# A change to a kernel

A Trainium2 kernel in Tile for eight cores. Each change is traced through the code before it is run; then its result is given, and at the end why.

## The inputs

From the reference program:

~~~python
kernel_name = 'mk_adaln_ffn_d1_seqx_r2_c54201'
_drawn_inputs = setup_float32
def setup_float32(seed: int=0):
    np.random.seed(seed)
    _w = jnp.asarray
    def _rec_inputs():
        import jax
        import jax.numpy as jnp
        _rk = jax.random.key(0)
        x = -0.000125 + 0.9999 * jax.random.normal(jax.random.fold_in(_rk, 1), (8, 512, 1024), jnp.float32)
        _lenS = 512 - jax.random.randint(jax.random.fold_in(_rk, 7), (8,), 0, max(1, 512 // 4) + 1, jnp.int32)
        _lenS2 = 512 - jax.random.randint(jax.random.fold_in(_rk, 8), (8,), 0, max(1, 512 // 4) + 1, jnp.int32)
        cond_2048 = 0.000782532 + 0.100527 * jax.random.normal(jax.random.fold_in(_rk, 11), (8, 1024), jnp.float32)
        return (x, cond_2048)
    x, cond_2048 = _rec_inputs()
    def _L0_cond_setup():
        import jax, jax.numpy as jnp
        import numpy as np
        key = jax.random.key(0)
        k1, k2, k3 = jax.random.split(key, 3)
        B, L, D, K = (4, 2048, 1024, 4)
        x = jax.random.normal(k1, (B, L, D), dtype=jnp.float32)
        w = jax.random.normal(k2, (K, 1, D), dtype=jnp.float32) * 0.1
        b = jax.random.normal(k3, (D,), dtype=jnp.float32) * 0.1
        return {'x': x, 'w': w, 'b': b}
    _L0_cond_all = _L0_cond_setup()
    _L0_cond_in = {k: v for k, v in _L0_cond_all.items() if k in ('b',)}
    del _L0_cond_all
    def _L0_ffn_setup():
        import jax, jax.numpy as jnp
        import numpy as np
        B, S, H, E = (2, 2048, 1024, 8)
        key = jax.random.key(0)
        k1, k2, k3 = jax.random.split(key, 3)
        x = jax.random.normal(k1, (B, S, H), dtype=jnp.float32)
        w_router = jax.random.normal(k2, (E, H), dtype=jnp.float32) * (1.0 / np.sqrt(H))
        w_experts = jax.random.normal(k3, (E, H, H), dtype=jnp.float32) * (1.0 / np.sqrt(H))
        return {'x': x, 'w_router': w_router, 'w_experts': w_experts}
    _L0_ffn_all = _L0_ffn_setup()
    _L0_ffn_in = {k: v for k, v in _L0_ffn_all.items() if k in ('w_router', 'w_experts')}
    del _L0_ffn_all
    return {'x': x, 'cond_2048': cond_2048, 'L0_cond_b': _L0_cond_in['b'], 'L0_ffn_w_router': _L0_ffn_in['w_router'], 'L0_ffn_w_experts': _L0_ffn_in['w_experts']}
def setup_float32(seed=0):
    import zlib
    import numpy as np
    out = dict(_drawn_inputs(seed))
    spreads = {}
    factors = {}
    for name, (base, spread) in spreads.items():
        noise = np.random.default_rng([zlib.crc32(name.encode()), seed]).standard_normal(out[name].shape)
        drawn = base * np.exp(spread * noise) if base else spread * noise
        out[name] = jnp.asarray(drawn.astype(out[name].dtype))
    for name, factor in factors.items():
        out[name] = (out[name] * factor).astype(out[name].dtype)
    return out
def setup_inputs():
    return {k: jnp.asarray(v).astype(jnp.bfloat16) for k, v in setup_float32(0).items()}
~~~

## The kernel

This version passes the check below. Parts that the changes do not touch are left out, as marked.

~~~python
from concourse import mybir
import concourse.bass as bass
import numpy as np
import ml_dtypes
from concourse.libnrt import PhysicalAddress, logical_to_physical_core_id
from concourse.kernels.custom_comms.operand import get_peer_info
bf = mybir.dt.bfloat16
f32 = mybir.dt.float32
i32 = mybir.dt.int32
ALU = mybir.AluOpType
AX = mybir.AxisListType
ALL = [list(range(8))]
NQ, S = 2, 3
ROW = 1026
# ... lines 15 to 20 left out
    return i.peer_pid, i.peer_routing_id, i.peer_dma_mask
def kernel(tc, ins, outs):
    nc = tc.nc
    x = ins["x"][:].flatten_outer_dims()
    w = ins["cond_2048"][:]
    b = ins["L0_cond_b"][:]
    wr = ins["L0_ffn_w_router"][:]
    W = ins["L0_ffn_w_experts"][:].flatten_outer_dims()
    out = outs[0][:].flatten_outer_dims()
    V, A, T, G = nc.vector, nc.scalar, nc.tensor, nc.gpsimd
    bfc = np.zeros((128, 640), dtype=ml_dtypes.bfloat16)
    bfc[:, 0:128] = np.eye(128)
    bfc[:, 128:256] = 1.0
    bfc[:, 256:384] = np.triu(np.ones((128, 128)), 1) - 1.0
    bfc[:, 384:512] = np.arange(128)[None, :]
    bfc[:, 512:576] = np.tile(np.eye(64), (2, 1))
    for j in range(2):
        o = 576 + 16 * j
        for pr in range(4):
            bfc[2 * pr + 1 - j, o + pr] = 1.0
        for e in range(8):
            bfc[8 + e, o + 4 + e] = 1.0
        if j == 0:
            bfc[16, o + 12] = 1.0
    bfc_d = nc.inline_tensor(bfc)
    fc = np.zeros((128, 336), dtype=np.float32)
    fc[:, 0:8] = 8 - np.arange(8)
    fc[:, 8:16] = 1.0
    fc[:, 16:24] = 0.0
    fc[:, 24:32] = np.arange(8)
    fc[:, 32:40] = 128.0 * S
    fc[:, 32] = 128.0 * (S - 1)
    fc[:, 40:48] = 128.0
    fc[:, 40] = 0.0
    fc[:, 48:48 + S] = 128.0 * np.arange(S)
    fc[:, 48] = -1.0
    fc[:, 52:52 + S] = 128.0 * (np.arange(S) - 1)
    fc[:, 56] = np.arange(128) + 1
    fc[:, 57:65] = np.arange(8)
    fc[:, 65] = 7 * S
    fc[:, 66:73] = np.arange(7) * S + 2
    for r in range(8):
        for q in range(NQ):
            for ch in range(2):
                o = 80 + 32 * ch + 2 * (r * NQ + q)
                fc[:, o] = 128.0 * (r * 4 + ch * NQ + q)
                fc[:, o + 1] = 128.0 * (r * NQ + q)
    fc[:, 144:272] = 1.0
    fc[:, 144:272:16] = 0.0
    fc[:, 272:304] = 1.0
    fc_d = nc.inline_tensor(fc)
    pc = np.zeros((8, 16), dtype=np.float32)
    pc[:, 0:8] = np.eye(8)
    pc[:, 8:8 + S] = (8 - np.arange(8))[:, None] * 8192.0 + 128.0 * np.arange(S)[None, :]
    pc_d = nc.inline_tensor(pc)
    pid = nc.partition_id()
    pidg = G.partition_id()
    ET = mybir.EngineType
    from contextlib import ExitStack
    def some(gen, n):
        for _ in range(n):
            if next(gen, "end") == "end":
                return
            yield
    def run(*gens):
        gens = list(gens)
        while gens:
            for g in list(gens):
                if next(g, "end") == "end":
                    gens.remove(g)
    with ExitStack() as es:
        pool = es.enter_context(tc.sbuf_pool(name="sb", bufs=1))
        rot = es.enter_context(tc.sbuf_pool(name="rot", bufs=2))
        rg = es.enter_context(tc.sbuf_pool(name="rg", bufs=3))
        pp = es.enter_context(tc.psum_pool(name="ps", bufs=2))
        pt = es.enter_context(tc.psum_pool(name="pt", bufs=2))
        pl = es.enter_context(tc.psum_pool(name="pl", bufs=1))
# ... lines 98 to 111 stand in the diff
        for a in range(4):
            nc.sync.dma_start(out=xs[a][0][:], in_=x[bass.ds(pid * 512 + a * 128, 128), :])
            if a == 0:
                nc.sync.dma_start(out=xs[a][1][1:128, :], in_=x[bass.ds(pid * 512, 127), :])
            else:
                nc.sync.dma_start(out=xs[a][1][:], in_=x[bass.ds(pid * 512 + a * 128 - 1, 128), :])
        act0 = front.tile([128, 1], bf, name="act0")
        A.copy(act0[:], warm[:, 0:1])
        cf = pool.tile([128, 336], f32, name="cf")
        nc.scalar.dma_start(out=cf[:], in_=fc_d[:])
        desc, caps, wmask, sid, sid0, pcol = cf[:, 0:8], cf[:, 32:40], cf[:, 40:48], cf[:, 48:48 + S], cf[:, 52:52 + S], cf[:, 56:57]
        nidx, lsrc, smask, sones = cf[:, 57:65], cf[:, 65:73], cf[:, 144:272], cf[:, 272:304]
        cp = pool.tile([128, 16], f32, name="cp")
# ... lines 125 to 135 stand in the diff
        pw = pl.tile([128, 16, 16], f32, name="pm")
        for hg in range(16):
            for j in range(2):
                T.matmul(pw[64 * j:64 * j + 64, hg, 0:13], lhsT=wb[:, hg * 64:(hg + 1) * 64], rhs=cb[0:17, 576 + 16 * j:576 + 16 * j + 13],
                         start=True, stop=True)
        w2f = front.tile([128, 16, 13], f32, name="w2f")
# ... lines 142 to 158 stand in the diff
                for h in range(8):
                    for j in range(2):
# ... lines 161 to 172 stand in the diff
        def const_logits():
            pc_ = pl.tile([128, 8], f32, name="pm")
            for hg in range(16):
                T.matmul(pc_[:], lhsT=w2b[:, hg, 12:13].to_broadcast([128, 128]), rhs=w2b[:, hg, 4:12], start=(hg == 0), stop=(hg == 15))
            V.tensor_copy(cst[:], pc_[:])
# ... lines 178 to 184 stand in the diff
            mx = pool.tile([128, NQ], f32, name="mx%d" % ch)
            V.tensor_reduce(mx[:], ls[:], axis=AX.X, op=ALU.max)
            yield
            eq = pool.tile([128, NQ, 8], f32, name="eq%d" % ch)
            V.tensor_tensor(eq[:], ls[:], mx[:].unsqueeze(2).to_broadcast([128, NQ, 8]), op=ALU.is_equal)
            yield
            V.tensor_tensor(eq[:], eq[:], desc.unsqueeze(1).to_broadcast([128, NQ, 8]), op=ALU.mult)
            yield
            et = pool.tile([128, NQ], f32, name="et%d" % ch)
            V.tensor_reduce(et[:], eq[:], axis=AX.X, op=ALU.max)
            ets[ch] = et
            yield
        def send_e(ch):
            cc.remote_dma_broadcast_einops(E[ch][:], ets[ch][:], remote_sem=cc.sems[ch], repeat="R p f -> S p R f")
            cc.wait_inc(cc.sems[ch], 16, acquire=[E[ch][:]])
        def conv(a):
            py = pp.tile([128, 2, 512], f32, name="mm")
            pe = pl.tile([128, 4, 80], f32, name="lg")
            for hg in range(16):
                o = pe[:, hg - 12, :] if hg >= 12 else py[:, hg // 6, (hg % 6) * 80:(hg % 6) * 80 + 80]
# ... lines 205 to 218 stand in the diff
            return y
        def send_y(a, y):
            cc.remote_dma_broadcast_einops(y_all[a // NQ][:, a % NQ], y[:], remote_sem=cc.sems[2 + a], repeat="R p f -> S R p f")
        def wait_y(a):
            cc.wait_inc(cc.sems[2 + a], 16, acquire=[y_all[a // NQ][:, a % NQ]])
        J = 8 * NQ
        carry = pool.tile([128, 4], f32, name="carry")
        V.memset(carry[:, 0:2], -1.0)
        V.memset(carry[:, 2:3], 1.0)
        V.memset(carry[:, 3:4], 0.0)
        class Meta:
            def __init__(self, ch):
                self.ch, self.c = ch, 0
                self.OHR = pool.tile([128, J, 128], bf, name="OHR")
            def sm(self, n, dt=f32):
                self.c += 1
                return pool.tile([128] + (n if isinstance(n, list) else [n]), dt, name="m%d_%d" % (self.ch, self.c))
            def counts(self):
                sm = self.sm
                self.Ej = E[self.ch][:].rearrange("p r a -> p (r a)")
                self.OH = OH = sm([8, J], bf)
                V.tensor_tensor(OH[:], self.Ej.unsqueeze(1).to_broadcast([128, 8, J]), desc.unsqueeze(2).to_broadcast([128, 8, J]), op=ALU.is_equal)
                OHf = OH[:].rearrange("p e j -> p (e j)")
                self.pm = pm = pl.tile([128, 2, 8 * J], f32, name="pm")
                T.matmul(pm[:, 0], lhsT=ones, rhs=OHf, start=True, stop=True)
                T.matmul(pm[:, 1], lhsT=ltri, rhs=OHf, start=True, stop=True)
                self.inc = sm([8, J])
                V.tensor_tensor_scan(self.inc[:].rearrange("p e j -> p (e j)"), smask, pm[:, 0], 0.0, op0=ALU.mult, op1=ALU.add)
            def ranks(self):
                sm, OH = self.sm, self.OH
                rk = sm([8, J])
                rkf = rk[:].rearrange("p e j -> p (e j)")
                V.tensor_tensor(rkf, self.inc[:].rearrange("p e j -> p (e j)"), self.pm[:, 1], op=ALU.add)
                yield
                V.tensor_tensor(rkf, rkf, OH[:].rearrange("p e j -> p (e j)"), op=ALU.mult)
                yield
                rkt = sm(J, i32)
                V.tensor_reduce(rkt[:], rk[:].rearrange("p e j -> p j e"), axis=AX.X, op=ALU.max)
                yield
                ri, ki = sm(J, i32), sm(J, i32)
                V.tensor_scalar(out=ri[:], in0=rkt[:], scalar1=127, scalar2=None, op0=ALU.bitwise_and)
                V.tensor_scalar(out=ki[:], in0=rkt[:], scalar1=-128, scalar2=None, op0=ALU.bitwise_and)
                yield
                rb = sm(J, bf)
                V.tensor_copy(rb[:], ri[:])
                Kt = sm(J)
                V.scalar_tensor_tensor(Kt[:], in0=self.Ej, scalar=8192.0, in1=ki[:], op0=ALU.mult, op1=ALU.add)
                self.Kt = Kt
                yield
                OHR = self.OHR
                h = J // 2
                V.tensor_tensor(OHR[:, 0:h], rb[:, 0:h].unsqueeze(2).to_broadcast([128, h, 128]), iota.unsqueeze(1).to_broadcast([128, h, 128]), op=ALU.is_equal)
                self.match(0, 1, cp[:, 8:9])
                yield
                V.tensor_tensor(OHR[:, h:J], rb[:, h:J].unsqueeze(2).to_broadcast([128, h, 128]), iota.unsqueeze(1).to_broadcast([128, h, 128]), op=ALU.is_equal)
                yield
                self.invert(0, 1)
                yield
            def match(self, s0, s1, key):
                n = s1 - s0
                sm = self.sm
                Mt = sm([J, n])
                V.tensor_tensor(Mt[:], self.Kt[:].unsqueeze(2).to_broadcast([128, J, n]), key.unsqueeze(1).to_broadcast([128, J, n]), op=ALU.is_equal)
                R = sm([J, 2, n], bf)
                P = sm([J, n], bf)
                V.tensor_scalar(out=P[:], in0=Mt[:], scalar1=pcol, scalar2=None, op0=ALU.mult)
                o = 80 + 32 * self.ch
                V.tensor_tensor(R[:], Mt[:].unsqueeze(2).to_broadcast([128, J, 2, n]), cf[:, o:o + 2 * J].rearrange("p (j k) -> p j k", k=2).unsqueeze(3).to_broadcast([128, J, 2, n]), op=ALU.mult)
                self.RP = (R, P)
            def invert(self, s0, s1):
                n = s1 - s0
                R, P = self.RP
                inv = pl.tile([128, 2, n], f32, name="pm")
                invf = inv[:].rearrange("p k s -> p (k s)")
                for j in range(J):
                    T.matmul(invf, lhsT=self.OHR[:, j, :], rhs=R[:, j].rearrange("p k s -> p (k s)"), start=(j == 0), stop=False)
                    T.matmul(inv[:], lhsT=self.OHR[:, j, :], rhs=P[:, j].unsqueeze(1).to_broadcast([128, 2, n]), start=False, stop=(j == J - 1))
                gi = self.sm([2, n], i32)
                V.tensor_scalar(out=gi[:], in0=inv[:], scalar1=-1.0, scalar2=0.0, op0=ALU.add, op1=ALU.max)
                si = self.sm(n, i32)
                em = self.sm(n)
# ... lines 300 to 306 stand in the diff
                sm = self.sm
                self.gi = {}
                m = sm(8, i32)
                V.tensor_scalar(out=m[:], in0=self.inc[:, :, J - 1], scalar1=127.0, scalar2=None, op0=ALU.add)
                yield
                Tn = sm(8, i32)
                V.tensor_scalar(out=Tn[:], in0=m[:], scalar1=-128, scalar2=None, op0=ALU.bitwise_and)
                yield
                fx = sm([S + 1, 8])
                own = fx[:, S, :]
                V.tensor_tensor(own, Tn[:], caps, op=ALU.min)
                yield
                ov = sm(8)
                V.tensor_tensor(ov[:], Tn[:], own, op=ALU.subtract)
                fs = sm([S, 8])
                V.tensor_tensor(fs[:], sid.unsqueeze(2).to_broadcast([128, S, 8]), own.unsqueeze(1).to_broadcast([128, S, 8]), op=ALU.is_ge)
                yield
                oo = sm([2, 8])
                V.tensor_tensor_scan(oo[:, 1], sones[:, 0:8], ov[:], 0.0, op0=ALU.mult, op1=ALU.add)
                fw = sm([S, 8])
                V.tensor_tensor(fw[:], fs[:], wmask.unsqueeze(1).to_broadcast([128, S, 8]), op=ALU.mult)
                yield
                V.tensor_tensor(oo[:, 0], oo[:, 1], ov[:], op=ALU.subtract)
                fi = sm([S, 8])
                V.tensor_tensor_scan(fi[:].rearrange("p s d -> p (s d)"), sones[:, 0:8 * S], fw[:].rearrange("p s d -> p (s d)"), 0.0, op0=ALU.mult, op1=ALU.add)
                yield
                v3 = sm([3, 8])
                V.tensor_copy(v3[:], cf[:, 8:32].rearrange("p (k e) -> p k e", k=3))
                V.tensor_tensor(fx[:, 0:S, :], fi[:], fw[:], op=ALU.subtract)
                V.scalar_tensor_tensor(v3[:, 1], in0=desc, scalar=8192.0, in1=oo[:, 0], op0=ALU.mult, op1=ALU.subtract)
                fl = sm(1)
                V.tensor_tensor(fl[:], fi[:, S - 2, 7:8], fi[:, S - 1, 7:8], op=ALU.add)
                yield
                V.tensor_scalar(out=fx[:, S - 1, :], in0=fi[:, S - 1, :], scalar1=-1.0, scalar2=fl[:], op0=ALU.mult, op1=ALU.add)
                yield
                V.tensor_scalar(out=fx[:, 0:S, 0], in0=sid0, scalar1=fi[:, S - 1, 7:8], scalar2=None, op0=ALU.add)
                V.tensor_tensor(v3[:, 1], v3[:, 1], caps, op=ALU.add)
                yield
                self.fs, self.fx, self.ovt = fs, fx, oo[:, 1, 7:8]
                fm = sm([S + 1, 8])
                V.tensor_tensor(fm[:], fx[:], cp[:, 0:8].unsqueeze(1).to_broadcast([128, S + 1, 8]), op=ALU.mult)
                yield
                g = sm(S + 1)
                V.tensor_reduce(g[:], fm[:], axis=AX.X, op=ALU.add)
                yield
                fr = sm(S)
                V.tensor_scalar(out=fr[:], in0=sid, scalar1=g[:, S:S + 1], scalar2=None, op0=ALU.is_ge)
                M2 = sm([S, 2, 8])
                V.tensor_tensor(M2[:], g[:, 0:S].unsqueeze(2).unsqueeze(3).to_broadcast([128, S, 2, 8]), oo[:].unsqueeze(1).to_broadcast([128, S, 2, 8]), op=ALU.is_ge)
                yield
                M = sm([S, 8])
                V.tensor_tensor(M[:], M2[:, :, 0], M2[:, :, 1], op=ALU.subtract)
                ok = sm(S)
                V.tensor_tensor(ok[:], fr[:], cp[:, 8:8 + S], op=ALU.mult)
                yield
                V.tensor_tensor(M[:], M[:], fr[:].unsqueeze(2).to_broadcast([128, S, 8]), op=ALU.mult)
                V.tensor_tensor(ok[:], cp[:, 8:8 + S], ok[:], op=ALU.subtract)
                yield
                Q = sm([3, S, 8])
                V.tensor_tensor(Q[:], M[:].unsqueeze(1).to_broadcast([128, 3, S, 8]), v3[:].unsqueeze(2).to_broadcast([128, 3, S, 8]), op=ALU.mult)
                yield
                tri = sm([3, S])
                V.tensor_reduce(tri[:], Q[:], axis=AX.X, op=ALU.add)
                yield
                key = sm(S)
                V.tensor_tensor(key[:], g[:, 0:S], tri[:, 0], op=ALU.mult)
                V.tensor_tensor(ok[:], ok[:], tri[:, 1], op=ALU.add)
                yield
                V.tensor_tensor(key[:], key[:], ok[:], op=ALU.add)
                self.key, self.tri = key, tri
                yield
            def rows(self):
                self.match(1, S, self.key[:, 1:S])
                yield
                self.invert(1, S)
                yield
            def weights(self):
                sm, tri = self.sm, self.tri
                regs = sm(3 * S, i32)
                V.tensor_copy(regs[:, 2 * S:3 * S], tri[:, 2])
                self.regs = regs
                held, old = carry[:, 0:2], carry[:, 2:4]
                for s in range(1, S):
                    v, xe = tri[:, 0, s:s + 1], tri[:, 2, s:s + 1]
                    H = sm(2)
                    V.tensor_scalar(out=H[:], in0=held, scalar1=xe, scalar2=None, op0=ALU.is_equal)
                    d = sm(2)
                    V.tensor_scalar(out=d[:], in0=held, scalar1=xe, scalar2=None, op0=ALU.subtract)
                    yield
                    h = sm(1)
                    V.tensor_reduce(h[:], H[:], axis=AX.X, op=ALU.add)
                    yield
                    nh = sm(1)
                    V.tensor_scalar(out=nh[:], in0=h[:], scalar1=-1.0, scalar2=1.0, op0=ALU.mult, op1=ALU.add)
                    yield
                    V.scalar_tensor_tensor(H[:], in0=old, scalar=nh[:], in1=H[:], op0=ALU.mult, op1=ALU.add)
                    V.tensor_tensor(regs[:, S + s:S + s + 1], nh[:], v, op=ALU.mult)
                    yield
                    u = sm(2)
                    V.tensor_scalar(out=u[:], in0=H[:], scalar1=v, scalar2=None, op0=ALU.mult)
                    t = sm(2)
                    V.tensor_scalar(out=t[:], in0=H[:], scalar1=-1.0, scalar2=1.0, op0=ALU.mult, op1=ALU.add)
                    yield
                    V.tensor_tensor(d[:], d[:], u[:], op=ALU.mult)
                    V.tensor_tensor(t[:], t[:], old, op=ALU.subtract)
                    V.scalar_tensor_tensor(regs[:, s:s + 1], in0=u[:, 1:2], scalar=2.0, in1=u[:, 0:1], op0=ALU.mult, op1=ALU.add)
                    yield
                    V.tensor_tensor(held, held, d[:], op=ALU.subtract)
                    V.scalar_tensor_tensor(old, in0=t[:], scalar=v, in1=old, op0=ALU.mult, op1=ALU.add)
                    yield
            def listing(self):
                sm = self.sm
                f = sm(8)
                p8 = sm(8)
                V.tensor_copy(f[:], self.fs[:, S - 1, :])
                V.tensor_copy(p8[:], self.fx[:, S - 1, :])
                yield
                V.tensor_copy(f[:, 0:1], self.fs[:, S - 2, 0:1])
                V.tensor_copy(p8[:, 0:1], self.fx[:, S - 2, 0:1])
                yield
                v = sm(8)
                V.tensor_scalar(out=v[:], in0=p8[:], scalar1=self.ovt, scalar2=None, op0=ALU.is_ge)
                yield
                V.tensor_tensor(v[:], v[:], f[:], op=ALU.mult)
                yield
                V.tensor_scalar(out=v[:], in0=v[:], scalar1=-1.0, scalar2=1.0, op0=ALU.mult, op1=ALU.add)
                yield
                c = sm(8)
                V.tensor_tensor_scan(c[:], sones[:, 0:8], v[:], 0.0, op0=ALU.mult, op1=ALU.add)
                vs = sm(8)
                V.tensor_tensor(vs[:], v[:], lsrc, op=ALU.mult)
                yield
                q = sm([8, 8])
                V.tensor_tensor(p8[:], c[:], v[:], op=ALU.subtract)
                yield
                V.tensor_tensor(q[:], nidx.unsqueeze(2).to_broadcast([128, 8, 8]), p8[:].unsqueeze(1).to_broadcast([128, 8, 8]), op=ALU.is_equal)
                yield
                V.tensor_tensor(q[:], q[:], vs[:].unsqueeze(1).to_broadcast([128, 8, 8]), op=ALU.mult)
                yield
                l8 = sm(8)
                V.tensor_reduce(l8[:], q[:], axis=AX.X, op=ALU.add)
                yield
                li = sm(9, i32)
                V.tensor_copy(li[:, 0:8], l8[:])
                V.tensor_tensor(li[:, 8:9], c[:, 7:8], cp[:, 0:1], op=ALU.mult)
                self.li = li
                yield
            def load_regs(self):
# ... lines 455 to 462 stand in the diff
                G.indirect_dma_start(out=t[:], out_offset=None, in_=x, in_offset=bass.IndirectOffsetOnAxis(ap=m.gi[s][:, 0], axis=0))
                m.xg.append(t)
        def gather_y(m, ss):
            for s in ss:
                t = rg.tile([128, 1024], bf, name="yg")
                G.indirect_dma_start(out=t[:], out_offset=None, in_=y_all[m.ch][:].rearrange("r q p f -> (r q p) f"),
                                     in_offset=bass.IndirectOffsetOnAxis(ap=m.gi[s][:, 1], axis=0))
                m.yg.append(t)
        def fetch(m, s):
            e = nc.values_load(m.regs[0:1, 2 * S + s:2 * S + s + 1], engines=[ET.SP], min_val=0, max_val=7)
# ... lines 473 to 483 stand in the diff
                T.transpose(px[:, hk, :], m.yg[s][:, hk * 128:(hk + 1) * 128], ident)
            m.yT[s] = rot.tile([128, 8, 128], bf, name="yT")
            A.copy(m.yT[s][:], px[:])
        def slot_m(m, s):
            pm = m.pm_[s] = pp.tile([128, 1024], f32, name="mm")
            for f in range(2):
                fs = slice(f * 512, (f + 1) * 512)
                T.matmul(pm[:, fs], lhsT=ident, rhs=m.xg[s][:, fs], start=True, stop=False)
                for hk in range(8):
                    wt = WT[:, bass.ds(m.b[s], 1), hk, fs].rearrange("p a d -> p (a d)") if s else WT[:, 0, hk, fs]
                    T.matmul(pm[:, fs], lhsT=m.yT[s][:, hk, :], rhs=wt, start=False, stop=(hk == 7))
        def slot_e(m, s):
            rs = res[m.ch][:, s, :]
            for f in range(2):
                A.copy(rs[:, f * 512:(f + 1) * 512], m.pm_[s][:, f * 512:(f + 1) * 512])
        def send(cc, items, first):
            for arm in tc.SwitchCoreId([ET.Pool], n=128):
                r = arm.logical % 8
                base = arm.logical - r
                dst = _pa(base)
                if r == 0:
                    if first:
# ... lines 506 to 515 stand in the diff
                                      bounds_check=4095, oob_is_err=False)
            tc.add_to_no_dep_group("sc", ii.ins)
# ... lines 518 to 527 stand in the diff
                if n == 8:
# ... lines 529 to 565 stand in the diff
            run(rA)
            partial(2, p2)
            y2 = conv_e(2, p2)
# ... lines 569 to 617 stand in the diff
            run(mB.weights())
            mB.load_regs()
            slot_t(mA, 2)
            foreign(mA, 2)
            slot_m(mA, 2)
            slot_e(mA, 2)
# ... lines 624 to 648 stand in the diff
        scatter_list(mB)
~~~

## The check

Each version is built for the chip and then run in the instruction-level simulator with its race detector on. The run must end, and the outputs must be finite and agree with the reference within bounds. A version can fail by a data race, a semaphore race, a deadlock, NaN or inf, wrong values, a read of memory that it has not written, or a refusal by the build. The simulator fills memory that was never written with NaN and refuses most reads of bytes that still belong to an earlier tile. Tile gives a tile its slot at its first write; tiles of one tag take their slots in the order in which the code first writes them, while other ready work may be reordered; a deadlock over slots is found when the kernel is built.

## Change 1, to the kernel above

~~~diff
--- before.py
+++ after.py
@@ -98,14 +98,19 @@
         fes = es.enter_context(ExitStack())
         front = fes.enter_context(tc.sbuf_pool(name="front", bufs=1))
         es.enter_context(tc.manual_schedule(engines={ET.PE, ET.Activation, ET.DVE, ET.Pool, ET.SP}))
-        wb = front.tile([17, 1024], bf, name="wb")
+        WT = pool.tile([128, 3, 8, 1024], bf, name="WT")
+        wb = WT[0:17, 1, 0, :]
         cb = pool.tile([128, 640], bf, name="cb")
         nc.scalar.dma_start(out=wb[0:8, :], in_=w)
         nc.sync.dma_start(out=cb[:], in_=bfc_d[:])
         G.dma_start(out=wb[16:17, :], in_=b.unsqueeze(0))
         nc.scalar.dma_start(out=wb[8:16, :], in_=wr)
         ident, ones, ltri, iota, id64 = cb[:, 0:128], cb[:, 128:256], cb[:, 256:384], cb[:, 384:512], cb[:, 512:576]
-        xs = [[front.tile([128, 1024], bf, name="xs%d_%d" % (a, j)) for j in range(2)] for a in range(4)]
+        big = pool.tile([128, 7 * S + 1, 1024], bf, name="recv1")
+        flat = big[:].rearrange("p s f -> p (s f)")
+        xs = [[flat[:, 13408 + 1024 * (2 * a + j):13408 + 1024 * (2 * a + j + 1)] for j in range(2)] for a in range(4)]
+        x2 = flat[:, 0:8288].rearrange("p (h c) -> p h c", c=518)
+        G.memset(x2[:, :, 0:6], 0.0)
         warm = front.tile([128, 128], bf, name="warm")
         V.memset(warm[:], 0.0)
         V.memset(xs[0][1][0:1, :], 0.0)
@@ -125,11 +130,11 @@
         nc.scalar.dma_start(out=cp[:], in_=pc_d[bass.ds(pid, 1), :].to_broadcast([128, 16]))
         bb = front.tile([128, 1024], bf, name="bb")
         nc.scalar.dma_start(out=bb[:], in_=b.partition_broadcast(128))
-        Wn = pool.tile([128, 8, 1024], bf, name="Wn")
-        def load_w(eng, row, h):
-            eng.dma_start(out=Wn[:, 2 * h:2 * h + 2, :], in_=W[bass.ds(row * 1024 + h * 256, 256), :].rearrange("(a p) d -> p a d", p=128))
-        for h in range(2):
-            load_w(nc.sync, pid, h)
+        Wn = [pool.tile([128, 8, 1024], bf, name="Wn")] * 2
+        def load_w(eng, k, row, h):
+            eng.dma_start(out=Wn[k][:, 2 * h:2 * h + 2, :], in_=W[bass.ds(row * 1024 + h * 256, 256), :].rearrange("(a p) d -> p a d", p=128))
+        for h in range(4):
+            load_w(nc.sync, 0, pid, h)
         wm = pt.tile([128, 8, 128], bf, name="tp")
         for i in range(28):
             T.transpose(wm[:, 0, :], warm[:], warm[:])
@@ -142,17 +147,15 @@
         V.tensor_copy(w2f[:], pw[:, :, 0:13])
         w2b = front.tile([128, 16, 13], bf, name="w2b")
         V.tensor_copy(w2b[:], pw[:, :, 0:13])
-        D = front.tile([128, 16, 4, 80], bf, name="D")
-        Vf = front.tile([128, 16, 4, 8], f32, name="Vf")
-        G.tensor_tensor(Vf[:], w2f[:, :, 0:4].unsqueeze(3).to_broadcast([128, 16, 4, 8]),
+        D = flat[:, 8288:13408].rearrange("p (h k c) -> p h k c", k=4, c=80)
+        Vf = WT[:, 2, 0, :].bitcast(f32).rearrange("p (h k e) -> p h k e", k=4, e=8)
+        G.tensor_tensor(Vf, w2f[:, :, 0:4].unsqueeze(3).to_broadcast([128, 16, 4, 8]),
                         w2f[:, :, 4:12].unsqueeze(2).to_broadcast([128, 16, 4, 8]), op=ALU.mult)
-        G.tensor_copy(D[:, :, :, 64:72], Vf[:])
-        G.tensor_tensor(D[:, :, :, 72:80], Vf[:], D[:, :, :, 64:72], op=ALU.subtract)
+        G.tensor_copy(D[:, :, :, 64:72], Vf)
+        G.tensor_tensor(D[:, :, :, 72:80], Vf, D[:, :, :, 64:72], op=ALU.subtract)
         for q in range(4):
             (G if q == 3 else V).tensor_tensor(D[:, 4 * q:4 * q + 4, :, 0:64], id64.unsqueeze(1).unsqueeze(1).to_broadcast([128, 4, 4, 64]),
                                                w2b[:, 4 * q:4 * q + 4, 0:4].unsqueeze(3).to_broadcast([128, 4, 4, 64]), op=ALU.mult)
-        x2 = front.tile([128, 16, 518], bf, name="x2")
-        G.memset(x2[:, :, 0:6], 0.0)
         def put_x(a):
             for g in range(2):
                 px = pt.tile([128, 8, 128], bf, name="tp")
@@ -161,12 +164,11 @@
                         hg = g * 8 + h
                         T.transpose(px[64 * j:64 * j + 64, h, :], xs[a][j][:, hg * 64:(hg + 1) * 64], ident)
                 A.copy(x2[:, g * 8:g * 8 + 8, 6 + a * 128:6 + (a + 1) * 128], px[:])
-        WT = pool.tile([128, 3, 8, 1024], bf, name="WT")
-        def put_wt(buf, fks):
+        def put_wt(k, buf, fks):
             for fk in fks:
                 px = pt.tile([128, 8, 128], bf, name="tp")
                 for hk in range(8):
-                    T.transpose(px[:, hk, :], Wn[:, fk, hk * 128:(hk + 1) * 128], ident)
+                    T.transpose(px[:, hk, :], Wn[k][:, fk, hk * 128:(hk + 1) * 128], ident)
                 dst = WT[:, bass.ds(buf, 1), :, fk * 128:(fk + 1) * 128].rearrange("p a h f -> p (a h) f") if not isinstance(buf, int) else WT[:, buf, :, fk * 128:(fk + 1) * 128]
                 A.copy(dst, px[:])
         cst = pool.tile([128, 8], f32, name="cst")
@@ -178,7 +180,10 @@
         ets, parts = {}, [pool.tile([128, NQ, 3, 16], f32, name="parts%d" % ch) for ch in range(2)]
         def top(ch):
             ls = pool.tile([128, NQ, 8], f32, name="ls%d" % ch)
-            V.tensor_reduce(ls[:], parts[ch][:].rearrange("p q k (l e) -> p q e (k l)", l=2), axis=AX.X, op=ALU.add)
+            if ch == 0:
+                V.tensor_reduce(ls[:], lgs[:].rearrange("p q (l e) -> p q e l", l=2), axis=AX.X, op=ALU.add)
+            else:
+                V.tensor_reduce(ls[:], parts[1][:].rearrange("p q k (l e) -> p q e (k l)", l=2), axis=AX.X, op=ALU.add)
             yield
             V.tensor_tensor(ls[:], ls[:], cst[:].unsqueeze(1).to_broadcast([128, NQ, 8]), op=ALU.add)
             yield
@@ -205,14 +210,22 @@
                 for pr in range(4):
                     T.matmul(o, lhsT=x2[:, hg, a * 128 + 2 * pr:a * 128 + 2 * pr + 128], rhs=D[:, hg, pr, :], start=(pr == 0), stop=(pr == 3))
             return py[:, :, 0:480].rearrange("p b (g c) -> p b g c", c=80), pe
+        def logits(ch):
+            lg = pl.tile([128, NQ, 16], f32, name="lg")
+            for q in range(NQ):
+                for hg in range(16):
+                    for pr in range(4):
+                        o = (ch * NQ + q) * 128 + 2 * pr
+                        T.matmul(lg[:, q], lhsT=x2[:, hg, o:o + 128], rhs=D[:, hg, pr, 64:80], start=(hg == 0 and pr == 0), stop=(hg == 15 and pr == 3))
+            return lg
         def partial(a, pv):
             py, pe = pv
-            t = parts[a // NQ]
+            t = parts[1]
             V.tensor_reduce(t[:, a % NQ, 0:2, :], py[:, :, :, 64:80].rearrange("p b g k -> p b k g"), axis=AX.X, op=ALU.add)
             V.tensor_reduce(t[:, a % NQ, 2, :], pe[:, :, 64:80].rearrange("p g k -> p k g"), axis=AX.X, op=ALU.add)
         def conv_e(a, pv):
             py, pe = pv
-            y = xs[a][1]
+            y = xs[a][1] if a < 2 else res[1][:, a - 2, :]
             V.tensor_tensor(y[:, 768:1024].rearrange("p (g c) -> p g c", c=64), pe[:, :, 0:64], bb[:, 768:1024].rearrange("p (g c) -> p g c", c=64), op=ALU.add)
             V.tensor_tensor(y[:, 0:768].rearrange("p (b g c) -> p b g c", b=2, c=64), py[:, :, :, 0:64],
                             bb[:, 0:768].rearrange("p (b g c) -> p b g c", b=2, c=64), op=ALU.add)
@@ -300,7 +313,7 @@
                 V.tensor_scalar(out=em[:], in0=inv[:, 0], scalar1=0.0, scalar2=8192.0, op0=ALU.is_equal, op1=ALU.mult)
                 V.scalar_tensor_tensor(si[:], in0=inv[:, 0], scalar=-1.0, in1=em[:], op0=ALU.add, op1=ALU.add)
                 for s in range(s0, s1):
-                    V.tensor_copy(res[self.ch][:, s, 1024:1026].bitcast(i32), si[:, s - s0:s - s0 + 1])
+                    V.tensor_copy(resi[self.ch][:, s:s + 1], si[:, s - s0:s - s0 + 1])
                     self.gi[s] = gi[:, :, s - s0:s - s0 + 1]
             gi, si = None, None
             def slots(self):
@@ -455,8 +468,10 @@
                 self.b = [None] + [nc.values_load(self.regs[0:1, s:s + 1], engines=[ET.PE, ET.Activation], min_val=0, max_val=2) for s in range(1, S)]
         E = [pool.tile([128, 8, NQ], f32, name="E%d" % ch) for ch in range(2)]
         y_all = [nc.dram_tensor("y_all%d" % ch, [8, NQ, 128, 1024], bf) for ch in range(2)]
-        recv = [pool.tile([128, 7 * S + 1, ROW], bf, name="recv0")]
-        res = [pool.tile([128, S, ROW], bf, name="res0")]
+        recv = [pool.tile([128, 7 * S + 1, 1024], bf, name="recv0"), big]
+        recvi = pool.tile([128, 2, 7 * S + 1], i32, name="recvi")
+        resi = [pool.tile([128, S], i32, name="resi%d" % ch) for ch in range(2)]
+        res = [pool.tile([128, S, 1024], bf, name="res%d" % ch) for ch in range(2)]
         def gather_x(m, ss):
             for s in ss:
                 t = rg.tile([128, 1024], bf, name="xg")
@@ -473,11 +488,11 @@
             n = nc.values_load(m.regs[0:1, S + s:S + s + 1], engines=[ET.SP], min_val=0, max_val=1)
             with tc.If(n == 1):
                 for h in range(4):
-                    load_w(nc.sync, e, h)
+                    load_w(nc.sync, s % 2, e, h)
         def foreign(m, s):
             n = nc.values_load(m.regs[0:1, S + s:S + s + 1], engines=[ET.PE, ET.Activation], min_val=0, max_val=1)
             with tc.If(n == 1):
-                put_wt(m.b[s], range(8))
+                put_wt(s % 2, m.b[s], range(8))
         def slot_t(m, s):
             px = pt.tile([128, 8, 128], bf, name="tp")
             for hk in range(8):
@@ -506,10 +521,15 @@
                         cc.wait_entry_barrier(synchronizes=[])
                     tot = sum(bin(_peer(_pa(base + q), dst)[2]).count("1") for q in range(1, 8))
                     for ch, s, sem in items:
-                        cc.wait_inc(sem, tot, acquire=[recv[ch][:, s:7 * S:S, :]])
+                        acq = [recv[ch][:, s:7 * S:S, :]]
+                        if s == 0:
+                            acq.append(recvi[:, ch, 0:7 * S])
+                        cc.wait_inc(sem, tot * len(acq), acquire=acq)
                     continue
                 pnc, rid, mask = _peer(arm.pa, dst)
                 for ch, s, sem in items:
+                    if s == 0:
+                        cc.remote_dma(recvi[:, ch, (r - 1) * S:r * S], resi[ch][:], remote_sem=sem, pid=pnc, routing_id=rid, dma_engine_mask=mask)
                     cc.remote_dma(recv[ch][:, (r - 1) * S + s, :], res[ch][:, s, :], remote_sem=sem, pid=pnc, routing_id=rid, dma_engine_mask=mask)
         def put(src, idx):
             ii = G.indirect_dma_start(out=out, out_offset=bass.IndirectOffsetOnAxis(ap=idx, axis=0), in_=src, in_offset=None,
@@ -518,10 +538,15 @@
             tc.declare_no_dep(ii.ins, group="sc", reason="disjoint rows")
         def scatter(ch, s, rs):
             for r in rs:
-                src = recv[ch][:, (r - 1) * S + s, :] if r < 8 else res[ch][:, s, :]
-                put(src[:, 0:1024], src[:, 1024:1026].bitcast(i32))
+                k = (r - 1) * S + s
+                if r < 8:
+                    put(recv[ch][:, k, :], recvi[:, ch, k:k + 1])
+                else:
+                    put(res[ch][:, s, :], resi[ch][:, s:s + 1])
+        def keep(m):
+            V.tensor_copy(recv[m.ch][:, 7 * S, :], res[m.ch][:, 1, :])
+            V.tensor_copy(recvi[:, m.ch, 7 * S:7 * S + 1], resi[m.ch][:, 1:2])
         def scatter_list(m):
-            flat = recv[m.ch]
             lidx = pool.tile([128, 8], i32, name="lidx%d" % m.ch)
             cnt = nc.values_load(m.li[0:1, 8:9], engines=[ET.Pool, ET.Activation], min_val=0, max_val=8)
             def go(n):
@@ -529,37 +554,34 @@
                     return
                 with tc.If(cnt > n):
                     k = nc.values_load(m.li[0:1, n:n + 1], engines=[ET.Pool, ET.Activation], min_val=0, max_val=7 * S)
-                    src = flat[:, bass.ds(k, 1), :].rearrange("p a f -> p (a f)")
-                    st = rg.tile([128, 1024], bf, name="xg")
-                    A.copy(st[:], src[:, 0:1024])
-                    G.tensor_copy(lidx[:, n:n + 1], src[:, 1024:1026].bitcast(i32))
+                    st = rg.tile([128, 1024], bf, name="st")
+                    A.copy(st[:], recv[m.ch][:, bass.ds(k, 1), :].rearrange("p a f -> p (a f)"))
+                    G.tensor_copy(lidx[:, n:n + 1], recvi[:, m.ch, bass.ds(k, 1)])
                     put(st[:], lidx[:, n:n + 1])
                     go(n + 1)
             go(0)
-        with tc.collective(replica_groups=ALL, shared_outs=[E[0][:], E[1][:], y_all[0][:], y_all[1][:]], sems=6) as cc:
+        with tc.collective(replica_groups=ALL, shared_outs=[E[0][:], E[1][:], y_all[0][:], y_all[1][:], recv[0][:], recv[1][:], recvi[:]], sems=12) as cc:
             put_x(0)
             const_logits()
             put_x(1)
+            lgs = logits(0)
+            run(top(0))
+            send_e(0)
             p0 = conv(0)
-            partial(0, p0)
             y0 = conv_e(0, p0)
             send_y(0, y0)
             p1 = conv(1)
-            partial(1, p1)
-            run(top(0))
-            send_e(0)
             y1 = conv_e(1, p1)
             send_y(1, y1)
             put_x(2)
             put_x(3)
-            for h in range(2, 4):
-                load_w(nc.scalar, pid, h)
             mA, mB = Meta(0), Meta(1)
             for m in (mA, mB):
                 m.xg, m.yg, m.yT, m.pm_ = [], [], {}, {}
+            put_wt(0, 0, [0])
+            mA.counts()
             p2 = conv(2)
-            mA.counts()
-            put_wt(0, [0, 1])
+            put_wt(0, 0, [1, 2, 3])
             sA, sB = mA.slots(), mB.slots()
             rA = mA.ranks()
             run(some(rA, 8), some(sA, 10))
@@ -569,49 +591,46 @@
             p3 = conv(3)
             partial(3, p3)
             y3 = conv_e(3, p3)
-            put_wt(0, [2, 3])
             gather_x(mA, [0])
             wait_y(0)
             wait_y(1)
             gather_y(mA, [0])
+            send_y(2, y2)
             run(sA, top(1))
-            put_wt(0, [4, 5])
+            put_wt(0, 0, [4, 5])
             run(mA.rows())
             send_e(1)
-            send_y(2, y2)
             gather_x(mA, [1])
             gather_y(mA, [1])
             send_y(3, y3)
             gather_x(mA, [2])
             gather_y(mA, [2])
-            put_wt(0, [6, 7])
             slot_t(mA, 0)
+            put_wt(0, 0, [6, 7])
             slot_m(mA, 0)
             slot_e(mA, 0)
             run(mA.weights())
             mA.load_regs()
             fetch(mA, 1)
+            send(cc, [(0, 0, cc.sems[6])], True)
+            with tc.If(pidg == 0):
+                scatter(0, 0, range(1, 9))
             slot_t(mA, 1)
-            wait_y(2)
-            wait_y(3)
-        fes.close()
-        late = es.enter_context(tc.sbuf_pool(name="late", bufs=1))
-        recv.append(late.tile([128, 7 * S + 1, ROW], bf, name="recv1"))
-        res.append(late.tile([128, S, ROW], bf, name="res1"))
-        with tc.collective(replica_groups=ALL, shared_outs=[recv[0][:], recv[1][:]], sems=6) as cc:
             mB.counts()
             run(mB.ranks(), some(sB, 10))
             foreign(mA, 1)
             fetch(mA, 2)
             slot_m(mA, 1)
             slot_e(mA, 1)
+            wait_y(2)
+            wait_y(3)
             gather_x(mB, [0])
             gather_y(mB, [0])
-            send(cc, [(0, 0, cc.sems[0])], True)
-            with tc.If(pidg == 0):
-                scatter(0, 0, range(1, 9))
             run(sB)
             run(mB.rows())
+            send(cc, [(0, 1, cc.sems[7])], False)
+            with tc.If(pidg == 0):
+                scatter(0, 1, range(1, 8))
             slot_t(mB, 0)
             slot_m(mB, 0)
             slot_e(mB, 0)
@@ -624,25 +643,23 @@
             fetch(mB, 1)
             gather_x(mB, [1, 2])
             gather_y(mB, [1, 2])
-            send(cc, [(0, 1, cc.sems[1]), (1, 0, cc.sems[3])], False)
+            keep(mA)
+            run(mA.listing(), mB.listing())
+            send(cc, [(1, 0, cc.sems[9]), (0, 2, cc.sems[8])], False)
             with tc.If(pidg == 0):
-                scatter(0, 1, range(1, 8))
+                scatter(1, 0, range(1, 8))
+            scatter_list(mA)
             slot_t(mB, 1)
             foreign(mB, 1)
             fetch(mB, 2)
             slot_m(mB, 1)
             slot_e(mB, 1)
-            V.tensor_copy(recv[0][:, 7 * S, :], res[0][:, 1, :])
-            V.tensor_copy(recv[1][:, 7 * S, :], res[1][:, 1, :])
-            run(mA.listing(), mB.listing())
+            keep(mB)
             slot_t(mB, 2)
             foreign(mB, 2)
             slot_m(mB, 2)
             slot_e(mB, 2)
-            send(cc, [(0, 2, cc.sems[2]), (1, 1, cc.sems[4]), (1, 2, cc.sems[5])], False)
-        with tc.If(pidg == 0):
-            scatter(1, 0, range(1, 8))
-        scatter_list(mA)
+            send(cc, [(1, 1, cc.sems[10]), (1, 2, cc.sems[11])], False)
         with tc.If(pidg == 0):
             scatter(1, 1, range(1, 8))
             scatter(1, 0, [8])
~~~

### Trace

1. The diff, in order.
   - `wb` becomes `WT[0:17,1,0,:]`. `xs`, `x2` and `D` become ranges of `big`, which is later `recv[1]`.
   - `Wn` is one tile listed twice; all four quarters load on SP.
   - `Vf` becomes an f32 view of `WT[:,2,0,:]`.
   - `put_wt` and `load_w` gain `k`.
   - `top(0)` reads `lgs`; `logits` uses PSUM tag `lg`.
   - `y2`, `y3` go into `res[1]`.
   - Row indices move to `resi`/`recvi`, and rows shrink to 1024.
   - `send` adds one index DMA for s=0; `keep` is new; `st` is a new tag.
   - The two collectives merge into one with 12 semaphores, and the steps are reordered.

2. Do the ranges in `big` fit? `x2` needs 16*518 = 8288 elements, 0 to 8288. `D` needs 16*4*80 = 5120, 8288 to 13408. `xs` takes 8*1024 from 13408 to 21600. The tile has 22*1024 = 22528. Nothing overlaps. `Vf` needs 16*4*8 = 512 f32, exactly 2048 bytes of WT row (2,0). `wb` lies in buffer 1, disjoint from it. PE reads `wb` in the `pw` matmuls and GpSimd reads `Vf`, both long before `foreign` writes buffers 1 or 2. The GpSimd operands are all SBUF.

3. Does SBUF hold it? Growth is large, so bytes are added, padded to 32.
   - WT 49152, two receive tiles 90112, Wn 16384, OHR 4096, two `res` 12288: 172032.
   - rot 4096; rg with xg, yg, st three each 18432: 194560.
   - Front (act0 32, warm 256, bb 2048, w2f 832, w2b 416): 3584, giving 198144.
   - cb, cf, cp, cst, parts, carry, E, recvi, resi, lidx: 1280+1344+64+32+768+32+128+192+64+64 = 3968, giving 202112.
   - `top` tiles 2*192 = 384, giving 202496.
   - Per Meta: counts 768, ranks 800, match 480, invert 192, slots 1600, weights 448, listing 512 = 4800; two are 9600, giving 212096.
   
   The Trainium skill's SBUF page gives about 208 KiB usable on trn2. About 700 bytes remain. It fits on printed tiles; any tiles in the left-out lines are not counted.

4. Is `logits(0)` right? For q=1, pr=3, the lhsT range is 134 to 262; `put_x(0)` and `put_x(1)` fill through 6+256 = 262. `D[...,64:80]` holds 8 high and 8 low parts, matching `(l e)` with l=2. Each q opens with start at hg=0, pr=0 and ends before the next q opens, so the bank-wide clear from q=1 removes only bits of a finished group; the PSUM page says data stay. `top(0)` reads `lg` before `conv(0)` takes the single slot. `parts[0]` is now neither written nor read. `partial` is called for a=2 and 3, filling both rows of `parts[1]` before `top(1)`.

5. Wn and WT order. `put_wt` covers 0, then 1 to 3, then 4,5, then 6,7: all eight before `slot_m(mA, 0)`. `fetch(mA, 1)` follows these reads in code; `foreign(mA, 1)` reads before `fetch(mA, 2)` refills. The shared tile keeps both indices equivalent.

6. Index exchange: is slot 1 or 2 of `resi` sent unwritten? The DMA goes at s=0 but carries all three columns. For A, `run(mA.rows())` precedes the (0,0) send. For B, `run(mB.rows())` precedes the (1,0) send. Both `invert` calls have written by then. The destination for r=1 is columns 0 to 3, for r=7 columns 18 to 21. Column 21 comes only from `keep`. The wait is `tot * 2` for two DMAs per peer with equal masks, and `tot` alone for s=1,2, which matches the single DMA each.

7. Can a remote row land in `recv[1]` on core 0 while `x2`, `D` or `xs` is still used? A peer's (1,0) send stands on Pool after `wait_y(3)` and the B gathers. Core 0's y3 follows `conv(3)`, the last PE read of `x2` and `D`; matmuls complete in program order. For y0 and y1, the other legs of core 0's broadcast could be slower: rows 14 to 17 hold the source. Yet each peer passes `wait_y(0)` and `wait_y(1)` before its `send_e(1)`, and `mB.counts()` everywhere needs E[1] from all eight. Every leg has therefore landed before any B row is sent. That closes the receive side.

8. `res[1]` rows 0 and 1 are y2/y3 sources, overwritten by `slot_e(mB, 0)` and `slot_e(mB, 1)`. `wait_y(2)` at 16 includes the core's own leg only; the legs to peers are not acknowledged back. What protects the source is the dependency recorded for the DMA's read of `y[:]` against the ACT write, as for any local tile. Both accesses use the same tile and named ranges, so the write-after-read pair is visible. The left-out lines do not show any exemption.

9. Deadlock over Pool? Core 0 blocks in `send(... sems[6])` until seven peers send (0,0). The peers need E[0], E[1], y0 to y3 from core 0; all are issued on its Pool queue before. Peers never wait on a later core 0 message. With the order (1,0), then (0,2), both sides agree and semaphores are distinct: 0-1, 2-5, 6-11. `wait_entry_barrier` on core 0 comes after its broadcasts in the same collective; a repeated wait on a passed barrier asks for no new signal on the printed lines.

10. Slot rotation: `xg` number 4 (mB 0) needs mA 0 released by `slot_m(mA, 0)`, earlier in code. Numbers 5 and 6 need mA 1 and 2, whose `slot_m` calls are also earlier. `yg` behaves likewise. `st` no longer competes with `xg`.

11. `scatter_list(mA)` now runs inside the collective. It may read k from 0 to 21: rows s=0,1,2 were acquired by semaphores 6, 7, 8, and row 21 was written by `keep(mA)`. On other cores `cnt` is c*cp[0] = 0. `keep(mB)` touches row 21, elements 21504 and up, sharing 96 elements with `xs[3][1]`, last read in `put_x(3)`. It also stands after `slot_e(mB, 1)` and before `scatter_list(mB)`.

12. Weighing: no certain fault appears. The riskiest new access is the remote write into `big`, closed by the y3 wait and the E[1] exchange. The `res[1]` reuse rests on the tracked DMA read, and space is closed with only about 700 bytes. The forecast is a pass, with residual risk in those two and in the repeated barrier wait.

Verdict before the run: it passes the check (chance of passing: 66 in 100).

### Result

The version passed the check.

## Why change 1 passed

A near version failed with a data race:

~~~text
concourse.bass_interp.WorkerRaceCondition: Worker process crashed during simulation: 1 (exit code 1)
Worker 1 raised bass_rust.RaceCondition: Multi-core race on recv1_135: prior op issued by core 0, current op issued by core 7 (detected on core 0)
[cut]
~~~

From that version to this one:

~~~diff
--- before.py
+++ after.py
@@ -226,5 +226,5 @@
         def conv_e(a, pv):
             py, pe = pv
-            y = xs[a][1]
+            y = xs[a][1] if a < 2 else res[1][:, a - 2, :]
             V.tensor_tensor(y[:, 768:1024].rearrange("p (g c) -> p g c", c=64), pe[:, :, 0:64], bb[:, 768:1024].rearrange("p (g c) -> p g c", c=64), op=ALU.add)
             V.tensor_tensor(y[:, 0:768].rearrange("p (b g c) -> p b g c", b=2, c=64), py[:, :, :, 0:64],
~~~

The riskiest place is the source of a y broadcast lying in `big`, which is also `recv[1]`, the target of peers' rows. `wait_y(2)` and `wait_y(3)` count arrivals at one core. They say nothing about core 0's legs to other receivers.

The line that keeps it right is `y = xs[a][1] if a < 2 else res[1][:, a - 2, :]`. With plain `xs[a][1]`, y2 would occupy elements 18528 to 19552 of `big` and y3 20576 to 21600. Core 7 writes rows 18, 19 and 20, elements 18432 to 21504. The message names `recv1_135`, a prior op of core 0 and a current op of core 7. The pair is likely core 0's y2 or y3 broadcast read and a core 7 row send.

`res[1]` receives no remote write, so its local reuse by `slot_e` is ordered by Tile.

y0 and y1 may stay in `big`. On each core `gather_y(mA, [0])` reads all of `y_all[0]` and waits for both counts. It stands on Pool before `send_e(1)`, and B rows depend on E[1] from all eight cores. The rule comes from the collective's settled facts and the code: as called in this kernel, `wait_inc` only declares a count, and later uses of the acquired buffer wait.

On a chip. No chip run of this version is shown, and a pass in the simulator leaves that open.

The trace in hindsight. The forecast was right. Step 7 decided most of it, closing `x2`, `D`, y0 and y1, though its "each peer passes `wait_y(0)`" is false: that call holds nothing, and the gather waits. Step 8's "includes the core's own leg only" holds only for the legs of this core's own broadcast; as an account of the count it is false, since the 16 is 2 from each of eight senders. It did see that legs to peers are not acknowledged, but not that y2 and y3 had to leave `big`.

Step 9 is false in "Core 0 blocks in send": `wait_inc` executes nothing, and the scatters wait. Its "repeated wait on a passed barrier" stands under `if first:`, true in one send. Step 12 repeats it as a doubt. Steps 3 and 8 rested partly on left-out lines. The result settles the space and barrier doubts.

To carry over. When a broadcast source shares memory with a buffer that peers write, check for a chain from the end of the broadcast's read to each peer's write, such as one from every receiver's arrival, which served here for y0 and y1; for these broadcasts a count of arrivals at one core does not cover the sender's other legs.
